# A change to a kernel

A Trainium2 kernel in raw Bass. Each change is traced through the code before it is run; then its result is given, and at the end why.

## The inputs

From the reference program:

~~~python
kernel_name = 'mk_adaln_ffn_d2_seqx_r8_e472f6'
~~~

The reference program's inputs, by name, type and shape:

~~~text
x: float32 [32, 128, 128]
cond_1024: float32 [32, 128]
L0_cond_gate_w: float32 [384, 4]
L0_cond_gate_b: float32 [4]
L0_cond_time_w: float32 [128, 8]
L0_cond_time_b: float32 [8]
L0_cond_ew1: float32 [4, 128, 512]
L0_cond_eb1: float32 [4, 512]
L0_cond_ew2: float32 [4, 512, 128]
L0_cond_eb2: float32 [4, 128]
L0_cond_sw1: float32 [128, 512]
L0_cond_sb1: float32 [512]
L0_cond_sw2: float32 [512, 128]
L0_cond_sb2: float32 [128]
L0_ffn_w_router: float32 [128, 8]
L0_ffn_w_gating: float32 [128, 8]
L0_ffn_w_gate: float32 [8, 128, 512]
L0_ffn_w_up: float32 [8, 128, 512]
L0_ffn_w_down: float32 [8, 512, 128]
L1_cond_W_router: float32 [8, 256]
L1_cond_router_bias: float32 [8]
L1_cond_s_w1: float32 [2, 256, 128]
L1_cond_s_w3: float32 [2, 256, 128]
L1_cond_s_w2: float32 [2, 128, 256]
L1_cond_r_w1: float32 [8, 128, 128]
L1_cond_r_w2: float32 [8, 128, 128]
L1_ffn_U1: float32 [128, 32]
L1_ffn_V1: float32 [32, 512]
L1_ffn_b1: float32 [512]
L1_ffn_U2: float32 [512, 32]
L1_ffn_V2: float32 [32, 128]
L1_ffn_b2: float32 [128]
~~~

## The kernel

This version passes the check below. Parts that the changes do not touch are left out, as marked.

~~~python
from contextlib import ExitStack
import concourse.bass as bass
from concourse import mybir
ALU = mybir.AluOpType
ACT = mybir.ActivationFunctionType
F32 = mybir.dt.float32
F32R = mybir.dt.float32r
AX = mybir.AxisListType.X
P = 128
NB = 32
NT = NB * P
BLK = 512
NBLK = NT // BLK
SEG = (0, 42, 86, 128)
LATE = NBLK - 3
LAG = 5
NH = LAG + 1
NS = 6
NG = 3
NZ = 4
NO = 2
WARM = 2
SM = {}
# ... lines 24 to 30 left out
SMALL = _at
SOON = SM["m2"][1]
AW = 1024
BW = 1536
UP = 2048
DN = 1536
FW = 1184
BIG = 3e38
FULL, SMALL_GROUPS, WIDE = 12, 8, 2
NGRP = FULL + SMALL_GROUPS
NPAIR = 4 * NGRP
def group_order():
    rows = [(4 * i, 4 if i < FULL else 2 if i < NGRP - WIDE else 3, i) for i in range(NGRP)]
    of = {"F": rows[:FULL], "H": rows[FULL:NGRP - WIDE], "T": rows[NGRP - WIDE:]}
    return [of[c].pop(0) for c in "HFFFHFTFFHFTFFHFFHFH"]
def group_slots():
    slots = [4 * i + j + 1 for i in range(FULL) for j in range(4)]
    for i in range(SMALL_GROUPS):
        a = 4 * FULL + 2 * i + 1
        slots += [a, a + 1, a + 4 if i >= SMALL_GROUPS - WIDE else -1, -1]
    return slots
GROUPS = group_order()
FRONT = 6
UROW = 1024 + 4
DROW = 1024 + 1 + P
NR = 3
LOW = slice(64, 96)
class Item:
    def __init__(self, kind, blk, ex, f, last):
        self.kind, self.blk, self.ex, self.f, self.last = kind, blk, ex, f, last
        self.cols = GROUPS[blk][1] * P if kind == "G" else BLK
        self.whole = kind == "F" and (f % 2 == 1 and (blk, f) != (NBLK - 1, 3) if blk >= LATE else (blk, f) in ((0, 1), (2, 1)))
        self.inplace = kind in "AG"
        self.border = ex if kind == "R" and blk % 2 == 1 and blk < NBLK - 1 else 0
        self.later = self.border == 6 or (kind, blk, ex) == ("R", NBLK - 1, 5)
class Order:
    def __init__(self, sem):
        self.sem, self.at = sem, {}
    def add(self, key):
        self.at[key] = len(self.at) + 1
    def of(self, key):
        return self.sem, self.at[key]
# ... lines 73 to 83 left out
    def shared(blk):
        return [Item("S", blk, f // 2, f % 2, False) for f in range(4)]
    def routed(blk):
        return [Item("R", blk, e, 0, e == 7) for e in range(8)]
    def final(blk):
        return [Item("F", blk, 0, f, f == 3) for f in range(4)]
# ... lines 90 to 98 left out
def bc(ap, axis, shape):
    return ap.unsqueeze(axis).to_broadcast(shape)
def build(nc, x_d, small_d, pack_d, wa_d, wb_d, wc_d, wf_d, scr_d, wup_d, wdown_d, out_d):
    with ExitStack() as ctx:
        def sb(name, shape, dt=F32, c=None):
            return (c or ctx).enter_context(nc.sbuf_tensor(name, shape, dt))
        def sem(name):
            return ctx.enter_context(nc.semaphore(name))
        XT = sb("XT", [P, NBLK, BLK])
        XHL = sb("XHL", [P, NBLK, 2, BLK], F32R)
        XH, XL = XHL[:, :, 0, :], XHL[:, :, 1, :]
        XSAMPLE = XT[:, :, :].rearrange("p b n -> p (b n)").rearrange("p (s t) -> p s t", t=P)
# ... lines 111 to 113 left out
        ST = sb("ST", [P, 2, BW])
        CWB = sb("CWB", [P, 2, 4 * BLK])
        HH = sb("HH", [P, NH, BLK], F32R)
        HL = sb("HL", [P, NH, BLK], F32R)
        TMP = sb("TMP", [P, 2, BLK])
        CB = sb("CB", [P, 2, BLK])
        LR = sb("LR", [P, NB, 16])
        TP = sb("TP", [P, NB, 8])
        Gs = sb("Gs", [P, 3, NB])
        Wseg = sb("Wseg", [P, 3, 4])
        WR = sb("WR", [P, 2, 8], F32R)
        RZ = sb("RZ", [P, 2, 224], F32R)
# ... lines 126 to 128 left out
        WP = sb("WP", [P, NPAIR])
# ... lines 130 to 140 left out
        GX = sb("GX", [P, NR, BLK], F32, actx)
        GHL = sb("GHL", [P, 2, 2, BLK], F32R, actx)
        AC = sb("AC", [P, NB + 4, P], F32, actx)
        WAS = sb("WAS", [P, 2, 2, 512], F32R, actx)
        GWU = sb("GWU", [P, NR, UROW], F32R, actx)
        GWD = sb("GWD", [P, NR, DROW], F32R, actx)
        WM = sb("WM", [P, 2, BLK], F32, actx)
        actx.close()
        Hf = sb("Hf", [P, NS, BLK])
        FOLD = sb("FOLD", [P, 12, 32])
        WBH1 = sb("WBH1", [P, BW], F32R)
        WBL1 = sb("WBL1", [P, BW], F32R)
        WCH = sb("WCH", [P, UP], F32R)
        WCL = sb("WCL", [P, UP], F32R)
        V2S = sb("V2S", [P, P], F32R)
        V1S = sb("V1S", [P, BLK], F32R)
        Sg = sb("Sg", [P, NG, BLK])
        WD = sb("WD", [P, 12, 4, 32], F32R)
        U2S = sb("U2S", [P, 4, 4, 32], F32R)
        U2F = sb("U2F", [P, BLK])
        PH = sb("PH", [P, BLK], F32R)
        PS = sb("PS", [P, 2, BLK], F32R)
        QS = sb("QS", [P, BLK], F32R)
        ps = [ctx.enter_context(nc.psum_tensor(f"ps{i}", [P, BLK], F32)) for i in range(8)]
        WBH, WBL = [WBH0, WBH1], [WBL0, WBL1]
        zb, ob, ab = ps[0:NZ], ps[NZ:NZ + NO], ps[NZ + NO:8]
        def S(name):
            return sm[:, SM[name][0]:SM[name][1]]
        def col(name, i=0):
            a = SM[name][0] + i
            return sm[:, a:a + 1]
        f_x = [sem(f"f_x{i}") for i in range(NBLK)]
        f_sm, f_sm2, f_pack = sem("f_sm"), sem("f_sm2"), sem("f_pack")
        f_st = [sem("f_st0"), sem("f_st1")]
        f_wa = [sem(f"f_wa{i}") for i in range(5)]
        f_tile, f_tile2 = sem("f_tile"), sem("f_tile2")
        s_tile_hi, s_tile_lo = sem("s_tile_hi"), sem("s_tile_lo")
        f_scr = [[sem(f"f_scr{i}{g}") for g in range(2)] for i in range(2)]
        f_cw = [sem("f_cw0"), sem("f_cw1")]
        f_first = [sem(f"f_first{i}") for i in range(NBLK)]
        f_wex = [sem(f"f_wex{i}") for i in range(4)]
        f_gx, f_gu, f_gd = [[sem(f"{n}{i}") for i in range(NR)] for n in ("f_gx", "f_gu", "f_gd")]
        f_gate = [[sem(f"f_gate{p}{i}") for i in range(8)] for p in range(2)]
        f_u2 = sem("f_u2")
        f_out = [sem(f"f_out{i}") for i in range(NBLK)]
        s_zero = sem("s_zero")
        s_warm = sem("s_warm")
        s_z = sem("s_z")
        s_down = sem("s_down")
        s_small = sem("s_small")
        s_act = sem("s_act")
        s_prod = sem("s_prod")
        s_gated = sem("s_gated")
        s_hi_act, s_hi_dve = sem("s_hi_act"), sem("s_hi_dve")
# ... lines 195 to 203 left out
        s_ab, s_ph, s_ps = sem("s_ab"), sem("s_ph"), sem("s_ps")
# ... lines 205 to 220 left out
        pos = {(it.kind, it.blk, it.ex, it.f): it for it in real}
# ... lines 222 to 226 left out
        def done(kind, blk, ex, f):
            return pos[kind, blk, ex, f].d
# ... lines 229 to 233 left out
        def when(times, after=0):
            return {t + after: b for b, t in enumerate(times)}
# ... lines 236 to 264 left out
        read_q, last_mm, add_y = when(t_f, 1), when(t_f, 5), when(t_f, 6)
# ... lines 266 to 331 left out
        def hidden(it):
            if it.kind in "AGF":
                return s_act, it.n + 1
            return (s_gated, n_gated[it.n]) if it.kind == "R" else (s_prod, n_prod[it.n])
        def hidden_place(it):
            return zb[it.z[0] % NZ][:, 0:it.cols] if it.inplace else Hf[:, it.n % NS, :]
        def z_free(z):
            it, j = z_users[z]
            if it.kind == "R":
                return s_gated, n_gated[it.n]
            if it.inplace:
                return lo[it.n]
            return (s_act, it.n + 1) if j == 0 else (s_prod, n_prod[it.n])
        def sg_free(it):
            n = it.n - NG
            while n >= 0:
                if real[n].kind in "BS":
                    return hidden(real[n])
                n -= NG
            return None
# ... lines 352 to 360 left out
        def o_free(u):
            return (s_fin, u + 1) if u < n_units_ab else (s_ps, u - n_units_ab + 1)
# ... lines 363 to 366 left out
        def acc_done(t):
            return s_acc, sum(GROUPS[g][1] for g in range(min(t + 1, NGRP))) + max(0, t + 1 - NGRP)
        def acc_a(b):
            return acc_done(NGRP - 1) if b < FRONT else (s_fin, pos["A", b, 0, 3].u + 1)
        ab_of, ab_done = {}, Order(s_ab)
        small = Order(s_small)
        ph = Order(s_ph)
        w_hi, w_lo = Order(s_w_hi), Order(s_w_lo)
        scr_slots = {}
        for k in range(slots):
# ... lines 377 to 421 left out
                small.add((four[k], "four"))
            if k in four_turn:
                ab_of[four_turn[k], "logits", 1] = len(ab_of)
                small.add((four_turn[k], "logits"))
            if k in four_logit:
                ab_done.add((four_logit[k], 7))
            if k in low_rank:
                ph.add(("P", low_rank[k]))
            if k in read_q:
                ph.add(("Q", read_q[k]))
                ab_done.add(("Q", read_q[k]))
            if k in last_mm:
                ab_of["y", last_mm[k]] = len(ab_of)
                small.add(("y", last_mm[k]))
            if k in add_y:
                ab_done.add(("y", add_y[k]))
            if LAG <= k < len(items) + LAG and items[k - LAG] and items[k - LAG].kind == "F":
                if items[k - LAG].new and items[k - LAG].blk < NBLK - 1:
                    ab_of["Q", items[k - LAG].blk] = len(ab_of)
            if k in split_wb:
                w_hi.add(("B",) + split_wb[k])
                w_lo.add(("B",) + split_wb[k])
            if k in split_wc:
                w_hi.add(("C",) + split_wc[k])
                w_lo.add(("C",) + split_wc[k])
# ... lines 447 to 450 left out
        ab_user = {i: key for key, i in ab_of.items()}
        def ab_bank(key):
            return ab[ab_of[key] % 2]
        def ab_free(key):
            user = ab_user[ab_of[key] - 2]
            if user == "gl":
                user = "t"
            if user[0] == "pick":
                return s_q4, 3 + user[1]
            if user[1:2] == ("four",):
                return s_four, 1 if user[0] == "A" else 2
            if user[1:2] == ("logits",):
                user = user[0], 7
            if user[:2] == ("A", "half"):
                user = "A", 4 * user[2] + 3
            return ab_done.of(user)
        def out_place(b):
            return CB[:, b % 2, :] if b < NBLK - 2 else Sg[:, b % 2, :]
        def q_bank(b):
            if b == NBLK - 1:
                return ob[(pos["R", b, 7, 0].u + 1) % NO]
            return ab_bank(("Q", b))
        def pick_place(g):
            v = lambda a: a.rearrange("p (t e) -> p t e", e=8)
            return [v(ab_bank(("pick", g))[:, i * 128:i * 128 + 128]) for i in range(3)]
        def ph_free(key):
            before = [k for k, v in ph.at.items() if v == ph.at[key] - 1]
            if not before:
                return None
            return (s_ps, before[0][1] + 1) if before[0][0] == "P" else ab_done.of(before[0])
# ... lines 481 to 486 left out
        st_count = {key: i + 1 for fills in st_fills for i, key in enumerate(fills)}
        for key in st_fills[1]:
            st_count[key] += 1
        def st_split(key):
            if key[0] == "B":
                return w_lo.of(("B", key[1], 2))
            return [w_lo.of(("C", 0, 512)), w_lo.of(("C", 1, 512)), small.of("fold"), w_hi.of("v2")][key[1]]
# ... lines 494 to 504 left out
        def gate_place(b, ex):
            if b % 2:
                return ST[:, ex // 3, ex % 3 * BLK:ex % 3 * BLK + BLK] if ex < 6 else TMP[:, ex - 6, :]
            return CWB[:, ex // 4, (ex % 4) * BLK:(ex % 4) * BLK + BLK]
        stage_a = [ST[:, 0, 0:AW], ST[:, 1, 0:AW], CWB[:, 0, 0:AW], CWB[:, 0, AW:2 * AW], CWB[:, 1, 0:AW]]
        def tokens(it, part):
            return GHL[:, it.blk % 2, part, 0:it.cols] if it.kind == "G" else XHL[:, it.blk, part, :]
        def tokens_loaded(g):
            return f_gx[g % NR], 16 * sum(GROUPS[i][1] for i in range(g % NR, g + 1, NR))
        def up_weights(it, j):
            if it.kind in "AG":
                a = it.f * P
                wh, wl = expert_weights(0 if it.kind == "A" else it.blk % NR + 1, 0)
                return wh[:, a:a + P], wl[:, a:a + P]
            if it.kind == "B":
                a = j * 512 + it.f * P
                return WBH[it.ex % 2][:, a:a + P], WBL[it.ex % 2][:, a:a + P]
            a = it.ex * 512 + j * 256 + it.f * P if it.kind == "S" else 1024 + it.ex * P
            return WCH[:, a:a + P], WCL[:, a:a + P]
        def down_weights(it):
            if it.kind in "AG":
                a = it.f * P
                wh, wl = expert_weights(0 if it.kind == "A" else it.blk % NR + 1, 1)
                return wh[:, a:a + P], wl[:, a:a + P]
            a = 1024 + it.f * P
            return WBH[it.ex % 2][:, a:a + P], WBL[it.ex % 2][:, a:a + P]
        def expert_weights(i, h):
            if i == 0:
                return WAS[:, h, 0, :], WAS[:, h, 1, :]
            w = (GWD if h else GWU)[:, (i - 1) % NR, :]
            return w[:, 0:512], w[:, 512:1024]
        def biases(g):
            return GWU[:, g % NR, 1024:UROW].bitcast(F32)
        def result_bias(g):
            return GWD[:, g % NR, 1024:1025].bitcast(F32)
        def result_mask(g):
            return GWD[:, g % NR, 1025:DROW].bitcast(F32)
        def block_sums(b):
            return AC[:, 4 * b:4 * b + 4, :].rearrange("p s t -> p (s t)")
        def low_weights(it):
            i = 2 * it.ex + it.f if it.kind == "S" else 4 + it.ex
            return (WD[:, i, :, :] if it.kind in "SR" else U2S[:, it.f, :, :]).rearrange("p r c -> p (r c)")
        def sync_program(e):
            e.dma_start(XT[:, 0, :], x_d[:, 0:BLK]).then_inc(f_x[0], 16)
            e.dma_start(stage_a[0][:, 512:AW], wa_d[:, 512:AW]).then_inc(f_wa[1], 16)
            e.dma_start(sm[:, 0:SOON], small_d[:, 0:SOON]).then_inc(f_sm, 16)
            for b in range(1, NBLK):
                e.dma_start(XT[:, b, :], x_d[:, b * BLK:(b + 1) * BLK]).then_inc(f_x[b], 16)
            e.dma_start(stage_a[1], wa_d[:, AW:2 * AW]).then_inc(f_st[1], 16)
            for i in range(2, 5):
                e.dma_start(stage_a[i], wa_d[:, i * AW:(i + 1) * AW]).then_inc(f_wa[i], 16)
# ... lines 556 to 558 left out
            for k in range(slots):
                for b, ex in gate_slots.get(k, []):
                    if b > 1:
                        e.wait_ge(s_gated, n_gated[pos["R", b - 2, ex, 0].n])
                    elif b and ex < 6:
                        e.wait_ge(*st_split(st_fills[ex // 3][-1]))
# ... lines 565 to 572 left out
                if k in turned_a:
                    g = turned_a[k]
                    e.wait_ge(*ab_done.of(("A", "turn", g)))
                    e.dma_start(scr_d[0, g], q3[:, 0:P]).then_inc(f_scr[0][g], 16)
                    e.wait_ge(f_scr[0][g], 16)
# ... lines 578 to 621 left out
                if k in load_d:
                    g = load_d[k]
                    e.wait_ge(s_fin, pos["G", g - NR, 0, 3].u + 1)
                    load_down(e, g, found[g])
                if k in fill_b:
# ... lines 627 to 636 left out
                    else:
                        e.wait_ge(s_wa_lo, 1)
                        e.wait_ge(s_wa0_lo, 1)
                    e.dma_start(ST[:, slot, :], wb_d[ex]).then_inc(f_st[slot], 16)
                if k in turned_b:
                    g = turned_b[k]
                    e.wait_ge(*ab_done.of(("B", "turn", g)))
                    e.dma_start(scr_d[1, g], q3[:, 0:P]).then_inc(f_scr[1][g], 16)
                if k in fill_c:
# ... lines 646 to 649 left out
                    if i < 2:
                        e.dma_start(ST[:, slot, 0:1024], wc_d[:, i * 1024:i * 1024 + 1024]).then_inc(f_st[slot], 16)
                    elif i == 2:
                        e.dma_start(ST[:, slot, 0:DN], wc_d[:, UP:UP + DN]).then_inc(f_st[slot], 16)
                    else:
                        e.dma_start(ST[:, slot, 0:FW], wf_d).then_inc(f_st[slot], 16)
                if k == whole_u2:
                    e.wait_ge(s_down, last_a)
                    e.dma_start(U2F[:, :], wf_d[:, 544:1056]).then_inc(f_u2, 16)
                if k in add_y:
                    b = add_y[k]
                    e.wait_ge(*ab_done.of(("y", b)))
                    e.dma_start(out_d[:, b * BLK:b * BLK + BLK], out_place(b)).then_inc(f_out[b], 16)
                if LAG <= k < len(items) + LAG and items[k - LAG]:
                    it = items[k - LAG]
                    if it.kind == "B" and it.last and it.blk % 4 == 3 and it.ex < 7:
                        g = it.blk // 4
                        e.wait_ge(s_fin, it.u + 1)
                        src = scr_d[0, g].rearrange("(e t) k -> e (t k)", e=8)[it.ex + 1].partition_broadcast(P)
                        e.dma_start(CWB[:, g, :], src).then_inc(f_cw[g], 16)
            for b in range(NBLK):
                e.wait_ge(f_out[b], 16)
        def indices(engine, g, a, b, most):
            _, v = nc.values_load_multi_w_load_instructions(
                index[0:1, GROUPS[g][2], a:b], engines=(engine,), min_val=0, max_val=most,
                skip_runtime_bounds_check_because="the table counts 32 samples and 4 experts and is clamped")
            return v
        def sources(g):
            v = indices(mybir.EngineType.SP, g, 0, 5, NB - 1)
            expert = nc.s_assert_within(v[4], 0, 3, skip_runtime_bounds_check_because="the table counts 4 experts and is clamped")
            return v[0:GROUPS[g][1]] + (expert,)
        def load_tokens(e, g, v):
            for j in range(GROUPS[g][1]):
                e.dma_start(GX[:, g % NR, j * P:j * P + P],
                            XSAMPLE[:, bass.ds(v[j], 1), :].rearrange("p s t -> p (s t)")).then_inc(f_gx[g % NR], 16)
        def load_up(e, g, v):
            e.dma_start(GWU[:, g % NR, :].bitcast(F32),
                        wup_d[bass.ds(v[-1], 1)].rearrange("x p n -> (x p) n")).then_inc(f_gu[g % NR], 16)
        def load_down(e, g, v):
            e.dma_start(GWD[:, g % NR, :].bitcast(F32),
                        wdown_d[bass.ds(v[-1], 1)].rearrange("x p n -> (x p) n")).then_inc(f_gd[g % NR], 16)
        def tensor_program(e):
# ... lines 692 to 697 left out
            for k in range(slots):
                if k == g_gates:
# ... lines 700 to 703 left out
                    for x in range(4):
                        mm = e.matmul(bk[:, 264 + NPAIR:264 + 2 * NPAIR], S("ones")[0:NB, :], pairs[0:NB, 1, x, :],
                                      start=x == 0, stop=x == 3)
                    mm.then_inc(s_small, 1)
                if k == text + 2:
                    e.wait_ge(*ab_free("text"))
# ... lines 710 to 739 left out
                if k in four:
# ... lines 741 to 746 left out
                    for q in range(4):
                        w = RZ[:, 0 if layer == "A" else 1, 96 - 32 * q:224 - 32 * q]
                        e.matmul(bk[:, :], w, XH[:, 4 + q, :], start=q == 0, stop=False)
                        mm = e.matmul(bk[:, :], w, XL[:, 4 + q, :], start=False, stop=q == 3)
                    mm.then_inc(s_small, 1)
                if k in four_turn:
                    layer = four_turn[k]
# ... lines 754 to 756 left out
                    for t in range(4):
                        mm = e.transpose(bk[:, t * P:t * P + P], CB[:, 0, t * P:t * P + P], S("ident"))
                    mm.then_inc(s_small, 1)
                if k in turn_b:
                    g = turn_b[k]
                    e.wait_ge(*ab_free(("B", "turn", g)))
                    e.wait_ge(s_q4, 3 + g)
                    e.transpose(ab_bank(("B", "turn", g))[:, 0:P], q4[:, :], S("ident")).then_inc(s_small, 1)
                if k == fold:
                    bk = ab_bank("fold")
                    e.wait_ge(*ab_free("fold"))
                    e.wait_ge(f_st[0], 16 * st_count["C", 2])
                    e.wait_ge(f_st[1], 16 * st_count["C", 3])
                    for i in range(12):
                        mm = e.matmul(bk[:, i * 32:i * 32 + 32], ST[:, 0, i * P:i * P + P], ST[:, 1, 0:32],
                                      start=True, stop=True)
                    mm.then_inc(s_small, 1)
                if k in last_mm:
                    b = last_mm[k]
                    bk = ab_bank(("y", b))
                    e.wait_ge(*ab_free(("y", b)))
                    e.wait_ge(*ab_done.of(("Q", b)))
                    e.matmul(bk[:, :], V2S[:, :], QS[:, :], start=True, stop=True).then_inc(s_small, 1)
                if k < len(items) and items[k]:
                    up(e, items[k])
                if k == g_in:
                    bk = ab_bank("gl")
                    e.wait_ge(s_gp, 1)
                    e.matmul(bk[0:NB, 4:12], sc[:, :], S("tw"), start=True, stop=True)
                    e.wait_ge(s_seg, 1)
                    e.wait_ge(s_gw, 2)
                    terms = [(0, 0), (1, 0), (2, 0), (0, 1), (1, 1), (1, 2), (2, 2)]
                    for n, (i, j) in enumerate(terms):
                        mm = e.matmul(bk[0:NB, 0:4], Gs[:, i, :], Wseg[:, j, :], start=n == 0, stop=n == len(terms) - 1)
                    mm.then_inc(s_small, 1)
                if k == g_table:
                    bk = ab_bank("t")
                    e.wait_ge(s_pairs, 1)
                    for x in range(4):
                        mm = e.matmul(bk[:, 264:264 + NPAIR], S("sample")[0:NB, :], pairs[0:NB, 0, x, :], start=x == 0,
                                      stop=x == 3)
                    mm.then_inc(s_small, 1)
                for it in downs.get(k, ()):
                    down(e, it)
                if k == g_sort:
# ... lines 802 to 805 left out
                    e.matmul(bk[0:NB, 260:264], S("ones")[0:NB, 0:NB], small4[0:NB, 3, :], start=True,
                             stop=True).then_inc(s_small, 1)
        def up(e, it):
            for j, z in enumerate(it.z):
                if z >= NZ:
                    e.wait_ge(*z_free(z - NZ))
                elif z == NZ - 1:
                    e.wait_ge(s_warm, 1)
                if it.kind == "F":
                    if it.f == 0:
                        e.wait_ge(s_ps, it.blk + 1)
                    e.matmul(zb[z % NZ][:, :], V1S[:, it.f * P:it.f * P + P], PS[:, it.blk % 2, :], start=True,
                             stop=True).then_inc(s_z, 1)
                    continue
                o = zb[z % NZ][:, 0:it.cols]
                wh, wl = up_weights(it, j)
                fresh = it.f == 0 and j == 0 and it.ex == 0
                if it.kind == "A" and it.blk == 0 and it.f < 3:
                    e.wait_ge(*((s_wa_hi, 1) if it.f == 2 else (s_tile_hi, it.f + 1)))
                if it.kind == "G" and it.f == 0:
                    e.wait_ge(s_g_hi, it.blk + 1)
                    e.wait_ge(f_gu[it.blk % NR], 16 * (it.blk // NR + 1))
                if it.kind == "B" and it.blk == 0 and it.f == 0:
                    e.wait_ge(*w_hi.of(("B", it.ex, j)))
                if it.kind == "S" and it.blk == 0 and fresh:
                    e.wait_ge(*w_hi.of("v2"))
                    e.wait_ge(s_u2, 4)
                if fresh and it.kind == "A":
                    if it.blk < NBLK - 2:
                        e.wait_ge(s_x_hi, it.blk + 1)
                    else:
                        e.wait_ge(s_x_end, 2 * it.blk - 11)
                if fresh and it.kind == "B":
                    e.wait_ge(s_a_hi, it.blk + 1)
                if fresh and it.kind == "S":
                    e.wait_ge(s_b_hi, it.blk + 1)
                e.matmul(o, wh, tokens(it, 0), start=True, stop=False)
                if it.kind == "A" and it.blk == 0 and it.f < 3:
                    e.wait_ge(*((s_wa0_lo, 1) if it.f == 2 else (s_tile_lo, it.f + 1)))
                if it.kind == "B" and it.blk == 0 and it.f == 0:
                    e.wait_ge(*w_lo.of(("B", it.ex, j)))
                e.matmul(o, wl, tokens(it, 0), start=False, stop=False)
                if fresh and it.kind == "A":
                    if it.blk == 0:
                        e.wait_ge(s_x_lo0, 1)
                    elif it.blk < NBLK - 2:
                        e.wait_ge(s_x_lo, it.blk)
                    else:
                        e.wait_ge(s_x_end, 2 * it.blk - 10)
                if fresh and it.kind == "G":
                    e.wait_ge(s_g_lo, it.blk + 1)
                if fresh and it.kind == "B":
                    e.wait_ge(s_a_lo, it.blk + 1)
                if fresh and it.kind == "S":
                    e.wait_ge(s_b_lo, it.blk + 1)
                e.matmul(o, wh, tokens(it, 1), start=False, stop=True).then_inc(s_z, 1)
# ... lines 862 to 903 left out
        def high(e, it):
            if it.hi_act:
                e.wait_ge(*hidden(it))
                if it.n >= NH:
                    e.wait_ge(s_down, it.n - NH + 1)
                e.activation(HH[:, it.n % NH, 0:it.cols], hidden_place(it), ACT.Copy).then_inc(s_hi_act, 1)
        def scalar_program(e):
# ... lines 911 to 922 left out
            for k in range(slots):
# ... lines 924 to 954 left out
                if k in split_b:
                    b = split_b[k]
                    e.wait_ge(*acc_done(t_of["B", b, 7]))
                    e.wait_ge(s_z, pos["B", b, 7, 3].z[1] + 1)
                    e.activation(XH[:, b, :], XT[:, b, :], ACT.Copy).then_inc(s_b_hi, 1)
                if k in four_copy:
                    layer = four_copy[k]
                    e.wait_ge(*small.of((layer, "four")))
                    e.activation(CB[:, 0, :], ab_bank((layer, "four", 1))[:, :], ACT.Copy).then_inc(s_four, 1)
                if k in soft_b:
                    g = soft_b[k]
                    e.wait_ge(*ab_done.of(("B", 4 * g + 3)))
                    e.activation(pick_place(g)[0], LR[:, 16 * g:16 * g + 16, 0:8], ACT.Sigmoid).then_inc(s_exp, 1)
                if k == odds:
                    e.wait_ge(*ab_done.of(("B", 7)))
                    e.activation(pick_place(1)[0], LR[:, 16:32, 0:8], ACT.Tanh, scale=0.125).then_inc(s_odds, 1)
                if k == odds + 2:
# ... lines 972 to 975 left out
                if k in low_rank:
                    b = low_rank[k]
                    e.wait_ge(s_down, pos["R", b, 7, 0].n + 1)
                    if ph_free(("P", b)):
                        e.wait_ge(*ph_free(("P", b)))
                    e.activation(PH[:, :], ob[pos["R", b, 7, 0].u % NO][:, :], ACT.Copy).then_inc(s_ph, 1)
                if k in read_q:
                    b = read_q[k]
                    e.wait_ge(s_down, pos["F", b, 0, 3].n + 1)
                    e.wait_ge(*ph_free(("Q", b)))
                    e.activation(PH[:, :], q_bank(b)[:, :], ACT.Copy).then_inc(s_ph, 1)
                if k in split_g:
                    g = split_g[k]
                    c = slice(0, GROUPS[g][1] * P)
                    e.wait_ge(*tokens_loaded(g))
                    if g >= 2:
                        e.wait_ge(s_z, pos["G", g - 2, 0, 3].z[0] + 1)
                    e.activation(GHL[:, g % 2, 0, c], GX[:, g % NR, c], ACT.Copy).then_inc(s_g_hi, 1)
                if k < len(items) and items[k]:
                    it = items[k]
# ... lines 996 to 1009 left out
                    elif it.kind == "R":
                        e.activation(zb[z % NZ][:, :], zb[z % NZ][:, :], ACT.Gelu).then_inc(s_act, 1)
                    else:
                        if sg_free(it):
                            e.wait_ge(*sg_free(it))
                        e.activation(Sg[:, it.n % NG, :], zb[z % NZ][:, :], ACT.Silu).then_inc(s_act, 1)
                if 2 <= k <= len(items) and items[k - 2] and items[k - 2].later:
                    high(e, items[k - 2])
                if k == 1 or 5 <= k <= len(items) and k not in (high_x4, first_f) and items[k - 1] and not items[k - 1].later:
                    high(e, items[k - 1])
                for it in read.get(k, ()):
                    if it.kind == "A" and it.blk < FRONT:
                        e.wait_ge(s_down, it.n + 1)
                        e.activation(block_sums(it.blk), ob[it.u % NO][:, :], ACT.Identity,
                                     bias=col("sb2")).then_inc(s_fin, 1)
        def vector_program(e):
            n_chain = [0]
            def link(i):
                n_chain[0] += 1
                i.then_inc(s_chain, 1)
            def after():
                e.wait_ge(s_chain, n_chain[0])
# ... lines 1032 to 1115 left out
                    def before(out, number):
                        wide = bc(bc(number, 1, [NB, 5, 4]), 3, shape)
                        link(e.tensor_tensor(more, wide, upto, ALU.is_gt))
                        after()
                        link(e.tensor_reduce(out, more.rearrange("p a e j -> p a (e j)"), AX, ALU.add))
                        after()
# ... lines 1122 to 1409 left out
            for k in range(slots):
# ... lines 1411 to 1475 left out
                if k in split_wb:
# ... lines 1477 to 1481 left out
                    elif ex == 1:
                        e.wait_ge(s_a_lo, NBLK)
                        e.wait_ge(*small.of(("A", 3)))
                    e.tensor_copy(WBH[ex % 2][:, c], ST[:, ex % 2, c]).then_inc(s_w_hi, 1)
                if k in split_wc:
                    i, a = split_wc[k]
                    o = i * 1024 + a
                    e.wait_ge(f_st[i], 16 * st_count["C", i])
                    e.wait_ge(s_down, last_a)
                    e.tensor_copy(WCH[:, o:o + 512], ST[:, i, a:a + 512]).then_inc(s_w_hi, 1)
                if k == split_v1:
                    e.wait_ge(f_st[1], 16 * st_count["C", 3])
                    link(e.tensor_copy(V1S[:, :], ST[:, 1, 32:544]))
                    after()
                    e.tensor_tensor(V1S[LOW, :], ST[LOW, 1, 32:544], V1S[LOW, :].bitcast(F32), ALU.subtract).then_inc(
                        s_w_hi, 1)
                if k == folded:
# ... lines 1499 to 1502 left out
                    e.tensor_scalar(FOLD[:, 4:12, :], bk[:, 128:384].rearrange("p (i c) -> p i c", c=32), 0.25, None,
                                    ALU.mult).then_inc(s_ab, 1)
                if k == split_v2:
                    link(e.tensor_copy(V2S[:, :], ST[:, 1, 1056:1184]))
# ... lines 1507 to 1509 left out
                if k in low_rank:
                    b = low_rank[k]
                    e.wait_ge(*ph.of(("P", b)))
                    if b >= 2:
                        e.wait_ge(s_z, pos["F", b - 2, 0, 3].z[0] + 1)
                    e.scalar_tensor_tensor(out=PS[:, b % 2, :], in0=PH[:, :].bitcast(F32), scalar=col("m2"),
                                           in1=ob[pos["R", b, 7, 0].u % NO][:, :], op0=ALU.mult,
                                           op1=ALU.add).then_inc(s_ps, 1)
                if k in read_q:
                    b = read_q[k]
                    e.wait_ge(*ph.of(("Q", b)))
                    if b:
                        e.wait_ge(*small.of(("y", b - 1)))
                    e.scalar_tensor_tensor(out=QS[:, :], in0=PH[:, :].bitcast(F32), scalar=col("m2"),
                                           in1=q_bank(b)[:, :], op0=ALU.mult, op1=ALU.add).then_inc(s_ab, 1)
                if k in add_y:
                    b = add_y[k]
                    e.wait_ge(*small.of(("y", b)))
                    if 2 <= b < NBLK - 2:
                        e.wait_ge(f_out[b - 2], 16)
                    e.scalar_tensor_tensor(out=out_place(b), in0=ab_bank(("y", b))[:, :], scalar=col("b2"),
                                           in1=XT[:, b, :], op0=ALU.add, op1=ALU.add).then_inc(s_ab, 1)
                if 1 <= k <= len(items) and items[k - 1] and items[k - 1].border == 7:
                    it = items[k - 1]
                    e.wait_ge(*hidden(it))
                    e.wait_ge(s_down, it.n - NH + 1)
                    e.tensor_copy(HH[:, it.n % NH, :], Hf[:, it.n % NS, :]).then_inc(s_hi_dve, 1)
                if k < len(items) and items[k] and items[k].kind in "BS":
                    it = items[k]
                    z = it.z[1]
                    e.wait_ge(s_act, it.n + 1)
                    e.wait_ge(s_z, z + 1)
                    e.wait_ge(*lo[it.n - NS])
                    e.tensor_tensor(Hf[:, it.n % NS, :], zb[z % NZ][:, :], Sg[:, it.n % NG, :], ALU.mult).then_inc(
                        s_prod, 1)
                for g, step in soft_at.get(k, []):
# ... lines 1546 to 1556 left out
                if 1 <= k <= len(items) and items[k - 1] and not items[k - 1].whole:
# ... lines 1558 to 1560 left out
                    if not it.hi_act and it.border != 7:
                        e.wait_ge(*hidden(it))
                        if it.n >= NH:
                            e.wait_ge(s_down, it.n - NH + 1)
                        e.tensor_copy(h, f).then_inc(s_hi_dve, 1)
                    if not it.lo_pool and it.border != 5:
# ... lines 1567 to 1578 left out
        def gpsimd_program(e):
# ... lines 1580 to 1586 left out
            for k in range(slots):
                if k in split_wa:
                    i, h = split_wa[k]
                    c = slice(h * 512, h * 512 + 512)
                    wh, wl = expert_weights(i, h)
                    e.wait_ge(f_st[1] if i == 1 else f_wa[i], 16)
                    if i > NR:
                        e.wait_ge(f_wex[i - NR - 1], 32)
# ... lines 1595 to 1597 left out
                if k == split_x4:
                    e.wait_ge(f_x[4], 16)
                    e.wait_ge(s_x_hi, 5)
                    e.tensor_tensor(XL[:, 4, :], XT[:, 4, :], XH[:, 4, :].bitcast(F32), ALU.subtract).then_inc(s_x_lo, 1)
                for b in split_x.get(k, ()):
                    e.wait_ge(f_x[b], 16)
                    if b == 5:
                        e.wait_ge(s_x_hi, 5)
                    e.tensor_copy(XH[:, b, :], XT[:, b, :]).then_inc(s_x_hi, 1)
                    e.wait_ge(s_x_hi, b + 1)
                    e.tensor_tensor(XL[:, b, :], XT[:, b, :], XH[:, b, :].bitcast(F32), ALU.subtract).then_inc(s_x_lo, 1)
                if k in split_wb:
                    ex, j = split_wb[k]
# ... lines 1611 to 1615 left out
                    i, a = split_wc[k]
                    o = i * 1024 + a
                    e.wait_ge(*w_hi.of(("C", i, a)))
                    e.tensor_tensor(WCL[:, o:o + 512], ST[:, i, a:a + 512], WCH[:, o:o + 512].bitcast(F32),
                                    ALU.subtract).then_inc(s_w_lo, 1)
                if k == whole_u2 + 2:
                    e.wait_ge(f_u2, 16)
                    e.memset(U2F[:, :].rearrange("p (f r c) -> p f r c", f=4, r=4)[:, :, 3, :], 0.0).then_inc(s_u2, 1)
                if k == stack_u2:
                    u2 = ST[:, 1, 544:1056].rearrange("p (f r c) -> p f r c", f=4, r=4)
                    e.wait_ge(f_st[1], 16 * st_count["C", 3])
                    for r in range(3):
                        e.tensor_copy(U2S[:, :, r, :], u2[:, :, r, :]).then_inc(s_u2, 1)
                    e.wait_ge(s_u2, 1)
                    e.tensor_tensor(U2S[:, :, 3, :], u2[:, :, 3, :], U2S[:, :, 0, :].bitcast(F32),
                                    ALU.subtract).then_inc(s_u2, 1)
                if k == folded + 1:
                    e.wait_ge(s_fold, 1)
                    e.wait_ge(*ab_done.of("fold"))
                    for r in range(3):
                        e.tensor_copy(WD[:, :, r, :], FOLD[:, :, :]).then_inc(s_wd, 1)
# ... lines 1637 to 1639 left out
                if LAG <= k < len(items) + LAG and items[k - LAG] and items[k - LAG].kind == "G" and items[k - LAG].f == 1:
# ... lines 1641 to 1643 left out
                    if g == 0:
                        e.wait_ge(*ab_done.of("t"))
                    if g >= 2:
                        e.wait_ge(s_fin, pos["G", g - 2, 0, 3].u + 1)
                    e.wait_ge(f_gd[g % NR], 16 * (g // NR + 1))
                    e.tensor_tensor(WM[:, g % 2, 0:n * P].rearrange("p (s t) -> p s t", t=P),
# ... lines 1650 to 1688 left out
        def _(e):
            sync_program(e)
        @block.tensor
        def _(e):
            tensor_program(e)
        @block.scalar
        def _(e):
            scalar_program(e)
        @block.vector
        def _(e):
            vector_program(e)
        @block.gpsimd
        def _(e):
            gpsimd_program(e)
def kernel(**inputs):
# ... lines 1704 to 1709 left out
    def rows(w):
        return w.reshape(-1, P, w.shape[-1]).transpose(1, 0, 2).reshape(P, -1)
    def cols(v):
        return v.reshape(-1, P).T
    def every(v):
        return np.broadcast_to(v.reshape(1, -1), (P, v.size))
# ... lines 1716 to 1718 left out
    small = {
# ... lines 1720 to 1726 left out
        "odd": every(np.tile(np.r_[3:33:2, 30, 30].astype(f32), 4)),
# ... lines 1728 to 1734 left out
    small = np.concatenate([small[n] for n in SM], 1)
# ... lines 1736 to 1750 left out
    u2 = rows(np.tile(a["L1_ffn_U2"], (1, 4)))
    wf = [a["L1_ffn_U1"], np.tile(a["L1_ffn_V1"], (4, 1)), u2, np.tile(a["L1_ffn_V2"], (4, 1))]
    nc = bacc.Bacc("TRN2", target_bir_lowering=False, num_devices=1)
    arrays, args = {}, []
    for name, v in [("x", x), ("small", small), ("pack", pack), ("wa", np.concatenate(wa, 1)), ("wb", wb),
# ... lines 1756 to 1758 left out
        args.append(nc.dram_tensor(f"in_{name}_dram", v.shape, mybir.dt.from_np(v.dtype), kind="ExternalInput").ap())
    args.append(nc.dram_tensor("scratch", (2, 2, P, P), F32, kind="Internal").ap())
    args.append(nc.dram_tensor("expert_up", (4, P, UROW), F32, kind="Internal").ap())
    args.append(nc.dram_tensor("expert_down", (4, P, DROW), F32, kind="Internal").ap())
    args.append(nc.dram_tensor("out_0_dram", (P, NT), F32, kind="ExternalOutput").ap())
# ... lines 1764 to 1769 left out
~~~

## The check

Each version is built for the chip and then run in the instruction-level simulator with its race detector on. The run must end, and the outputs must be finite and agree with the reference within bounds. A version can fail by a data race, a semaphore race, a deadlock, NaN or inf, wrong values, a read of memory that it has not written, or a refusal by the build. The simulator fills memory that was never written with NaN and refuses most reads of bytes that still belong to an earlier tile.

## Change 1, to the kernel above

~~~diff
--- before.py
+++ after.py
@@ -161,6 +161,7 @@
         PH = sb("PH", [P, BLK], F32R)
         PS = sb("PS", [P, 2, BLK], F32R)
         QS = sb("QS", [P, BLK], F32R)
+        V2F = sb("V2F", [P, P])
         ps = [ctx.enter_context(nc.psum_tensor(f"ps{i}", [P, BLK], F32)) for i in range(8)]
         WBH, WBL = [WBH0, WBH1], [WBL0, WBL1]
         zb, ob, ab = ps[0:NZ], ps[NZ:NZ + NO], ps[NZ + NO:8]
@@ -182,6 +183,7 @@
         f_gx, f_gu, f_gd = [[sem(f"{n}{i}") for i in range(NR)] for n in ("f_gx", "f_gu", "f_gd")]
         f_gate = [[sem(f"f_gate{p}{i}") for i in range(8)] for p in range(2)]
         f_u2 = sem("f_u2")
+        s_v2 = sem("s_v2")
         f_out = [sem(f"f_out{i}") for i in range(NBLK)]
         s_zero = sem("s_zero")
         s_warm = sem("s_warm")
@@ -428,12 +430,20 @@
             if k in low_rank:
                 ph.add(("P", low_rank[k]))
             if k in read_q:
-                ph.add(("Q", read_q[k]))
-                ab_done.add(("Q", read_q[k]))
+                if read_q[k] == NBLK - 1:
+                    ph.add(("first half", NBLK - 1))
+                    ph.add(("Q", NBLK - 1))
+                else:
+                    ph.add(("Q", read_q[k]))
+                    ab_done.add(("Q", read_q[k]))
             if k in last_mm:
                 ab_of["y", last_mm[k]] = len(ab_of)
+                if last_mm[k] == NBLK - 1:
+                    small.add(("first half", NBLK - 1))
                 small.add(("y", last_mm[k]))
             if k in add_y:
+                if add_y[k] == NBLK - 1:
+                    ab_done.add(("first half", NBLK - 1))
                 ab_done.add(("y", add_y[k]))
             if LAG <= k < len(items) + LAG and items[k - LAG] and items[k - LAG].kind == "F":
                 if items[k - LAG].new and items[k - LAG].blk < NBLK - 1:
@@ -539,6 +549,9 @@
             return GWD[:, g % NR, 1024:1025].bitcast(F32)
         def result_mask(g):
             return GWD[:, g % NR, 1025:DROW].bitcast(F32)
+        HALVES = (slice(0, BLK // 2), slice(BLK // 2, BLK))
+        last_q = PH[:, :].bitcast(F32)
+        y_banks = ab_bank(("y", NBLK - 1)), zb[0]
         def block_sums(b):
             return AC[:, 4 * b:4 * b + 4, :].rearrange("p s t -> p (s t)")
         def low_weights(it):
@@ -658,8 +671,13 @@
                     e.dma_start(U2F[:, :], wf_d[:, 544:1056]).then_inc(f_u2, 16)
                 if k in add_y:
                     b = add_y[k]
-                    e.wait_ge(*ab_done.of(("y", b)))
-                    e.dma_start(out_d[:, b * BLK:b * BLK + BLK], out_place(b)).then_inc(f_out[b], 16)
+                    if b == NBLK - 1:
+                        for c, key in zip(HALVES, ("first half", "y")):
+                            e.wait_ge(*ab_done.of((key, b)))
+                            e.dma_start(out_d[:, b * BLK:b * BLK + BLK][:, c], out_place(b)[:, c]).then_inc(f_out[b], 16)
+                    else:
+                        e.wait_ge(*ab_done.of(("y", b)))
+                        e.dma_start(out_d[:, b * BLK:b * BLK + BLK], out_place(b)).then_inc(f_out[b], 16)
                 if LAG <= k < len(items) + LAG and items[k - LAG]:
                     it = items[k - LAG]
                     if it.kind == "B" and it.last and it.blk % 4 == 3 and it.ex < 7:
@@ -668,7 +686,7 @@
                         src = scr_d[0, g].rearrange("(e t) k -> e (t k)", e=8)[it.ex + 1].partition_broadcast(P)
                         e.dma_start(CWB[:, g, :], src).then_inc(f_cw[g], 16)
             for b in range(NBLK):
-                e.wait_ge(f_out[b], 16)
+                e.wait_ge(f_out[b], 32 if b == NBLK - 1 else 16)
         def indices(engine, g, a, b, most):
             _, v = nc.values_load_multi_w_load_instructions(
                 index[0:1, GROUPS[g][2], a:b], engines=(engine,), min_val=0, max_val=most,
@@ -775,8 +793,14 @@
                     b = last_mm[k]
                     bk = ab_bank(("y", b))
                     e.wait_ge(*ab_free(("y", b)))
-                    e.wait_ge(*ab_done.of(("Q", b)))
-                    e.matmul(bk[:, :], V2S[:, :], QS[:, :], start=True, stop=True).then_inc(s_small, 1)
+                    if b == NBLK - 1:
+                        e.wait_ge(s_v2, 3)
+                        for c, key, bk in zip(HALVES, ("first half", "Q"), y_banks):
+                            e.wait_ge(*ph.of((key, b)))
+                            e.matmul(bk[:, c], V2F[:, :], last_q[:, c], start=True, stop=True).then_inc(s_small, 1)
+                    else:
+                        e.wait_ge(*ab_done.of(("Q", b)))
+                        e.matmul(bk[:, :], V2S[:, :], QS[:, :], start=True, stop=True).then_inc(s_small, 1)
                 if k < len(items) and items[k]:
                     up(e, items[k])
                 if k == g_in:
@@ -982,8 +1006,13 @@
                 if k in read_q:
                     b = read_q[k]
                     e.wait_ge(s_down, pos["F", b, 0, 3].n + 1)
-                    e.wait_ge(*ph_free(("Q", b)))
-                    e.activation(PH[:, :], q_bank(b)[:, :], ACT.Copy).then_inc(s_ph, 1)
+                    if b == NBLK - 1:
+                        e.wait_ge(*ph_free(("first half", b)))
+                        for c in HALVES:
+                            e.activation(last_q[:, c], q_bank(b)[:, c], ACT.Copy).then_inc(s_ph, 1)
+                    else:
+                        e.wait_ge(*ph_free(("Q", b)))
+                        e.activation(PH[:, :], q_bank(b)[:, :], ACT.Copy).then_inc(s_ph, 1)
                 if k in split_g:
                     g = split_g[k]
                     c = slice(0, GROUPS[g][1] * P)
@@ -1517,18 +1546,25 @@
                                            op1=ALU.add).then_inc(s_ps, 1)
                 if k in read_q:
                     b = read_q[k]
-                    e.wait_ge(*ph.of(("Q", b)))
-                    if b:
-                        e.wait_ge(*small.of(("y", b - 1)))
-                    e.scalar_tensor_tensor(out=QS[:, :], in0=PH[:, :].bitcast(F32), scalar=col("m2"),
-                                           in1=q_bank(b)[:, :], op0=ALU.mult, op1=ALU.add).then_inc(s_ab, 1)
+                    if b < NBLK - 1:
+                        e.wait_ge(*ph.of(("Q", b)))
+                        if b:
+                            e.wait_ge(*small.of(("y", b - 1)))
+                        e.scalar_tensor_tensor(out=QS[:, :], in0=PH[:, :].bitcast(F32), scalar=col("m2"),
+                                               in1=q_bank(b)[:, :], op0=ALU.mult, op1=ALU.add).then_inc(s_ab, 1)
                 if k in add_y:
                     b = add_y[k]
-                    e.wait_ge(*small.of(("y", b)))
-                    if 2 <= b < NBLK - 2:
-                        e.wait_ge(f_out[b - 2], 16)
-                    e.scalar_tensor_tensor(out=out_place(b), in0=ab_bank(("y", b))[:, :], scalar=col("b2"),
-                                           in1=XT[:, b, :], op0=ALU.add, op1=ALU.add).then_inc(s_ab, 1)
+                    if b == NBLK - 1:
+                        for c, key, bk in zip(HALVES, ("first half", "y"), y_banks):
+                            e.wait_ge(*small.of((key, b)))
+                            e.scalar_tensor_tensor(out=out_place(b)[:, c], in0=bk[:, c], scalar=col("b2"),
+                                                   in1=XT[:, b, c], op0=ALU.add, op1=ALU.add).then_inc(s_ab, 1)
+                    else:
+                        e.wait_ge(*small.of(("y", b)))
+                        if 2 <= b < NBLK - 2:
+                            e.wait_ge(f_out[b - 2], 16)
+                        e.scalar_tensor_tensor(out=out_place(b), in0=ab_bank(("y", b))[:, :], scalar=col("b2"),
+                                               in1=XT[:, b, :], op0=ALU.add, op1=ALU.add).then_inc(s_ab, 1)
                 if 1 <= k <= len(items) and items[k - 1] and items[k - 1].border == 7:
                     it = items[k - 1]
                     e.wait_ge(*hidden(it))
@@ -1622,6 +1658,13 @@
                     e.wait_ge(f_u2, 16)
                     e.memset(U2F[:, :].rearrange("p (f r c) -> p f r c", f=4, r=4)[:, :, 3, :], 0.0).then_inc(s_u2, 1)
                 if k == stack_u2:
+                    e.memset(V2F[:, :], 0.0).then_inc(s_v2, 1)
+                    e.wait_ge(s_v2, 1)
+                    e.wait_ge(f_st[1], 16 * st_count["C", 3])
+                    e.tensor_copy(V2F[0:32, :], ST[0:32, 1, 1056:1184]).then_inc(s_v2, 1)
+                    e.wait_ge(s_v2, 2)
+                    e.tensor_copy(V2F[96:P, :], ST[96:P, 1, 1056:1184]).then_inc(s_v2, 1)
+                    e.wait_ge(s_v2, 3)
                     u2 = ST[:, 1, 544:1056].rearrange("p (f r c) -> p f r c", f=4, r=4)
                     e.wait_ge(f_st[1], 16 * st_count["C", 3])
                     for r in range(3):
~~~

### Trace

1. Inventory, in diff order.
- New SBUF tensor `V2F`, [128,128] F32, 512 B per partition, allocated after `QS`.
- New semaphore `s_v2`.
- Plan: for block 7, `ph` gets "first half" and "Q", and `ab_done` loses ("Q",7). `small` gets "first half" before "y". `ab_done` gets "first half" before "y".
- Names: `HALVES` is 0:256 and 256:512, `last_q` is `PH` as F32, and `y_banks` is the y bank plus `zb[0]`.
- Sync: two output DMAs for block 7, with a final wait of 32.
- Tensor: two F32 matmuls of 256 columns.
- Scalar: two half copies into `PH`.
- Vector: no `QS` for block 7; two half adds.
- GpSimd: a memset and two copies into `V2F`, before the `U2S` copies.

2. Do the counts agree?
- `s_ph`: the plan adds two keys at `read_q` for b=7, and the loop over `HALVES` increments twice. The "first half" matmul waits n+1 and the second waits n+2.
- `s_ab`: the plan drops ("Q",7), and vector skips that increment through `if b < NBLK - 1`. At `add_y` there are two keys and two increments.
- `s_small`: there are two keys in the `last_mm` slot and two matmul increments, in the same order.
- The printed consumers look keys up by name, so later values shift together.

3. Does anything still ask for ("Q",7) in `ab_done`? Tensor's `ab_done.of(("Q", b))` is now only in the else branch. `ab_free` starts from a user in `ab_of`, where Q is entered under `blk < NBLK - 1`, and it rewrites no user into a Q key. `ph_free(("Q",7))` is no longer called. The call `ph_free(("first half",7))` looks at the previous ph key, a P or a Q of block at most 6 in the second case, and both forms resolve. No printed lookup misses.

4. Is the arithmetic the same?
- `stack_u2` gives column groups r=0,1,2 the high part of U2 and r=3 the low part. `U2F` instead has whole U2 in r=0..2 and zero in r=3. So the whole q is group 0 plus group 3 in both forms.
- The old path splits q over the groups by `m2`, against `V2S`. The V1S code shows low V in `LOW`, rows 64:96; the matching V2S lines are partly left out.
- The new path has V2 whole in rows 0:32 and 96:128, and zeros in 32:96. The host tiles V2 four times, so both row ranges hold V2. The product is V2·(q0+q3).
- `last_q` is written through the F32 view and both matmul operands are F32, so nothing is rounded to F32R. Rows 32:96 of `last_q` are finite and meet zeros. The values agree.

5. `V2F` writes. The memset covers all 128 partitions and increments `s_v2` to 1, which is waited. The copies start at partitions 0 and 96, 32 rows each, with waits at 2 and 3. The Trainium skill (GPSIMD Engine Reference) says consecutive Pool instructions are no barrier between cores. Here every overlapping pair has a semaphore wait. Tensor waits `s_v2` 3 before its first read of `V2F`.

6. Can a gate DMA overwrite `ST[:,1,1056:1184]` while GpSimd copies it? For b=1 and ex 3..5, `gate_place` writes ST slot 1. The printed wait is `st_split(st_fills[ex // 3][-1])`; slot 1's last fill is B ex=7, so it is `w_lo.of(("B", 7, 2))`, a GpSimd increment. The old `U2S` copies read ST slot 1 columns 544:1056 on GpSimd too, and ex=4 covers 512:1024. Against the gate DMA they are protected by that wait, whose increment comes later in GpSimd's queue. If a left-out fill guard of slot 1 rests on `s_u2`, those increments now all follow `e.wait_ge(s_v2, 3)`, so the new copies are covered. If it rests on later GpSimd work, that is also behind the same wait. The fill guards are unseen; the placement keeps either kind valid.

7. Space for `V2F`. The tensors printed after `actx.close()` total 12288+1536+12288+16384+512+2048+6144+6144+2048+2048+2048+4096+2048 = 69632 B, so 70144 with `V2F`. The printed `actx` tensors come to 6144+8192+18432+8192+12336+13836+4096 = 71228 B. The later set stays below the earlier one, so the peak does not grow on the printed lines.

8. That also means `V2F` lies over an old `actx` tensor, at its tail. The memset comes before the `f_st[1]` wait; is it ordered after the old users? Fill C3 of slot 1 needs `w_lo.of(("C", 1, 512))`, which GpSimd itself increments, so that split is earlier in its queue. It waited `w_hi` for C, where vector waited `s_down, last_a`. Slot 1 also carried B ex=1 before, whose split waited `s_a_lo, NBLK`, so layer A's sums, masks and biases had been consumed. The memset is behind all of this.

9. `zb[0]` as the second y bank. F items take one z each, so F7's four z values cover all four banks and `zb[0]`'s last user is an F7 item. The activation that reads it feeds Hf and then a down matmul. Scalar waits `s_down, pos["F",7,0,3].n + 1` before the half copies, and tensor waits `ph` on those. No reader of `zb[0]` remains. An engine pair on one bank? Tensor writes `zb[0]` while vector reads the first half from the ab bank, and scalar reads `q_bank(7)` in `ob`: three distinct banks. Each half sits alone in its bank, so vector's read of half one never meets tensor's write of half two.

10. `PH` reuse. The half copies wait `ph_free`. If the previous key is P7, that is `s_ps` 8. If it is Q6, F7's up waited `s_ps` 8 too, and `s_down` of F7 follows. Vector's reads of `PH` are closed in both cases. The first matmul reads only columns 0:256 while scalar writes 256:512, so the bytes are disjoint.

11. The ab bank of y7 still has `ab_free(("y",7))`. The removed vector wait on y6 guarded `QS`, which block 7 no longer writes.

12. Output. `out_place(7)` is `Sg[:,1,:]`, written in halves, and each DMA waits its own `ab_done` key. The DMA page warns that two in-flight DMAs sharing a semaphore fool a partial wait. The only wait is the total, 32, so it is met only when both have landed. `XT[:, b, c]` and the y operands are [128,256], with one PSUM input per vector instruction, which is legal.

13. Weighing. No count, name, bank or shape is left open. The riskiest access is the second matmul into `zb[0]`, closed by `e.wait_ge(*ph.of((key, b)))` behind scalar's `s_down` wait. Next is the GpSimd read of ST slot 1, held by `e.wait_ge(s_v2, 3)` before the `U2S` copies, with its fill-side guard left out. The forecast is that the version passes.

Verdict before the run: it passes the check (chance of passing: 88 in 100).

### Result

The version passed the check. It also gave the right result on a Trainium2 chip.

## Why change 1 passed

A near version failed with a data race:

~~~text
PsumBankConflict: PSUM bank conflict (core 0): DVE READ(ps4) and the earlier Activation READ(ps4) both use PSUM bank 4, partitions 0-31, and nothing orders them: the earlier instruction is Activation instruction #1008 and engine DVE is only synchronized with Activation instructions through #1007.
Prior Instruction I-10121 : ACT Activation wait:S[s_ab]>=26 out=[dt.float32@PH_set:[[512, 128], [1, 256]]] in=[dt.float32@ps4_set:[[512, 128], [1, 256]], 0, 1, 0] func=ActivationFunctionType.Copy  update:S[s_ph]++1
Current Instruction I-13275 : DVE TensorCopy wait:S[s_ab]>=26 out=[dt.float32@PH_set+256:[[512, 128], [1, 256]]] in=[dt.float32@ps4_set+256:[[512, 128], [1, 256]]]  update:S[s_ab]++1
~~~

From that version to this one (the hunks that bear on the fault; 2 others are left out):

~~~diff
--- before.py
+++ after.py
@@ -431,6 +431,10 @@
                 ph.add(("P", low_rank[k]))
             if k in read_q:
-                ph.add(("Q", read_q[k]))
-                ab_done.add(("Q", read_q[k]))
+                if read_q[k] == NBLK - 1:
+                    ph.add(("first half", NBLK - 1))
+                    ph.add(("Q", NBLK - 1))
+                else:
+                    ph.add(("Q", read_q[k]))
+                    ab_done.add(("Q", read_q[k]))
             if k in last_mm:
                 ab_of["y", last_mm[k]] = len(ab_of)
@@ -791,6 +796,6 @@
                     if b == NBLK - 1:
                         e.wait_ge(s_v2, 3)
-                        for c, ready in zip(HALVES, (ph.of(("Q", b)), ab_done.of(("Q", b)))):
-                            e.wait_ge(*ready)
+                        for c, key, bk in zip(HALVES, ("first half", "Q"), y_banks):
+                            e.wait_ge(*ph.of((key, b)))
                             e.matmul(bk[:, c], V2F[:, :], last_q[:, c], start=True, stop=True).then_inc(s_small, 1)
                     else:
@@ -1002,9 +1007,10 @@
                     b = read_q[k]
                     e.wait_ge(s_down, pos["F", b, 0, 3].n + 1)
-                    e.wait_ge(*ph_free(("Q", b)))
                     if b == NBLK - 1:
-                        c = HALVES[0]
-                        e.activation(last_q[:, c], q_bank(b)[:, c], ACT.Copy).then_inc(s_ph, 1)
+                        e.wait_ge(*ph_free(("first half", b)))
+                        for c in HALVES:
+                            e.activation(last_q[:, c], q_bank(b)[:, c], ACT.Copy).then_inc(s_ph, 1)
                     else:
+                        e.wait_ge(*ph_free(("Q", b)))
                         e.activation(PH[:, :], q_bank(b)[:, :], ACT.Copy).then_inc(s_ph, 1)
                 if k in split_g:
@@ -1541,10 +1547,5 @@
                 if k in read_q:
                     b = read_q[k]
-                    if b == NBLK - 1:
-                        c = HALVES[1]
-                        e.wait_ge(s_down, pos["F", b, 0, 3].n + 1)
-                        e.wait_ge(*ab_done.of(("Q", b - 1)))
-                        e.tensor_copy(last_q[:, c], q_bank(b)[:, c]).then_inc(s_ab, 1)
-                    else:
+                    if b < NBLK - 1:
                         e.wait_ge(*ph.of(("Q", b)))
                         if b:
~~~

The easiest place to break is the evacuation of `q_bank(7)` in halves. The near version gave columns 0:256 to ScalarE and 256:512 to VectorE. Its vector branch waited only `s_down` and `ab_done.of(("Q", b - 1))`, so nothing ordered it after the scalar copy. The message names exactly this pair: ACT Activation from `ps4_set` into `PH_set`, and DVE TensorCopy from `ps4_set+256` into `PH_set+256`, both behind `S[s_ab]>=26`. The columns are disjoint but the bank is the same.

The deciding rule is in the message and in the PSUM skill page: two engines on one bank and quadrant at once collide, reads against reads included.

This version keeps both reads on one engine, `for c in HALVES: e.activation(last_q[:, c], q_bank(b)[:, c], ACT.Copy)`, and vector's block is guarded by `if b < NBLK - 1`. Tensor then waits `ph.of((key, b))` for each half.

The trace in hindsight. Step 9 decided it: scalar alone reads `q_bank(7)` in `ob`, while tensor and vector work in the ab bank and `zb[0]`. Step 13 ranked the `zb[0]` write as riskiest; the near run shows the `ob` evacuation was the place that broke, but its reason here was already on the page. Recounted: 69632, 70144 and 71228 bytes, and the `s_ph`, `s_small` and `s_ab` pairs, all hold. Steps 6 and 8 rest on left-out fill guards, step 4 partly on the left-out V2S split, and step 9 on the unseen item order for the last user of `zb[0]`. The pass settles these doubts for the simulated schedule; the separate chip run gave the right result.

To carry over. When a PSUM evacuation is split by columns to shorten a tail, check which engines read each bank: disjoint columns of one bank on ScalarE and VectorE still need an order, or one engine for both.
